# A change to a kernel

A Trainium2 kernel in raw Bass. Each change is traced through the code before it is run; then its result is given, and at the end why.

## The inputs

From the reference program:

~~~python
kernel_name = 'mk_conv_attn_hybrid_d2_conv_nchw256_a6ef21'
~~~

The reference program's inputs, by name, type and shape:

~~~text
x: float32 [4, 256, 64, 64]
L0_conv_Wq: float32 [256, 256]
L0_conv_bq: float32 [256]
L0_conv_Wk: float32 [256, 256]
L0_conv_bk: float32 [256]
L0_conv_Wv: float32 [256, 256]
L0_conv_bv: float32 [256]
L0_conv_Wo: float32 [256, 256]
L0_conv_bo: float32 [256]
L1_attn_Wp: float32 [128, 256]
L1_attn_bp: float32 [128]
L1_attn_Wg: float32 [1, 128]
L1_ffn_router_w: float32 [8, 256]
L1_ffn_w1: float32 [8, 256, 256]
L1_ffn_b1: float32 [8, 256]
L1_ffn_w2: float32 [8, 256, 256]
L1_ffn_b2: float32 [8, 256]
~~~

## The kernel

This version passes the check below. Parts that the changes do not touch are left out, as marked.

~~~python
import concourse.bass as bass
from concourse import mybir
from contextlib import ExitStack
LAG = {"N": -2, "A": -1, "V": -1, "B": 0, "C": 1, "D": 2, "E": 3, "S": 4}
EVERY = {}
def stage_runs(stage, at, blocks):
    return 0 <= at < blocks and at % EVERY.get(stage, 1) == 0
def stage_count(stage, at, blocks):
    return -(-min(max(at, 0), blocks) // EVERY.get(stage, 1))
class Iteration:
    def __init__(self, base, off, blocks):
        self.base, self.off, self.blocks = base, off, blocks
    def runs(self, stage):
        if self.base is not None:
            return True
        return stage_runs(stage, self.off - LAG[stage], self.blocks)
    def block(self, stage):
        at = self.off - LAG[stage]
        return at if self.base is None else self.base * 2 + at
    def pair(self, stage, back=0):
        at = (self.off - LAG[stage] - back) // 2
        return at if self.base is None else self.base + at
    def parity(self, stage):
        return (self.off - LAG[stage]) % 2
    def before(self):
        return Iteration(self.base, self.off - 1, self.blocks)
    def after(self):
        return Iteration(self.base, self.off + 1, self.blocks)
class Signal:
    def __init__(self, sem, order):
        self.sem, self.order = sem, order.split()
    def count(self, it, event):
# ... lines 33 to 40 left out
        for e in self.order:
            lag = LAG[e[0]]
            if it.base is None:
                n += stage_count(e[0], it.off - lag, it.blocks)
            else:
                n += it.off - lag
                slope += 2
        return n if it.base is None else it.base * slope + n
    def wait(self, eng, it, event):
        if it.runs(event[0]):
            eng.wait_ge(self.sem, self.count(it, event))
    def wait_before(self, eng, it, event):
        n = self.count(it, event) - 1
        if it.base is not None or n > 0:
            eng.wait_ge(self.sem, n)
def hybrid(nc, x, wqT, wkT, wvT, wo, bq, bk, bv, bo, wpT, bp, wg, rwT, w1, b1, w2, b2, out):
    f32 = mybir.dt.float32
    f32r = mybir.dt.float32r
    bf16 = mybir.dt.bfloat16
    i32 = mybir.dt.int32
    u32 = mybir.dt.uint32
    ALU = mybir.AluOpType
    ACT = mybir.ActivationFunctionType
    AX = mybir.AxisListType
    P = 128
    NI, C, H, W = x.shape
    CC = C // P
    HW = H * W
    NT = NI * HW
    ROWS = 8
    BT = ROWS * W
    KT = BT // P
    IB = H // ROWS
    NB = NI * IB
    PW = W + 2
    NBR = 4 * PW
    REAL = 4 * W
    VC = KT + 1
    EVERY["V"] = IB
    A = wpT.shape[1]
    E = rwT.shape[1]
    WIN = 64
    SCALE = float(C) ** -0.5
    EPS, TOKEN_EPS = 1e-5, 1e-5
    FAR = 1e30
    CAP = NT + BT
    NJ = 2 * NT // BT + E
    NJ += NJ % 2
    SPARE = NJ - 2 * NT // BT
    ROOM = E * CAP + SPARE * BT
    xv = x.rearrange("i (c p) h w -> p c i (h w)", p=P)
    ov = out.rearrange("i (c p) h w -> p c i (h w)", p=P)
    ctx = ExitStack()
    with ctx:
        def sb(name, shape, dt=f32):
            return ctx.enter_context(nc.sbuf_tensor(name, shape, dt))
        def sem(name):
            return ctx.enter_context(nc.semaphore(name))
        def sig(name, order):
            return Signal(sem(name), order)
        residual_v = nc.dram_tensor("residual", [NB, P, KT * C], f32).ap()
        sent = nc.dram_tensor("sent", [ROOM, C + 2], f32).ap()
        answers = nc.dram_tensor("answers", [2 * NT + 2 * (E + SPARE) * BT, C], f32).ap()
        ident = sb("ident", [P, P])
        group = sb("group", [P, P])
        ones = sb("ones", [P, P])
        onesb = sb("onesb", [P, P], bf16)
        earlier = sb("earlier", [P, P], bf16)
        far2 = sb("far2", [P, NBR])
        edge = sb("edge", [P, 1])
        halves = sb("halves", [P, 2, 4])
        expert_ids = sb("expert_ids", [P, E])
        wqk2 = sb("wqk2", [P, 2, CC, C], f32r)
        wvo2 = sb("wvo2", [P, 2, CC, C + 2], f32r)
        rw_s = sb("rw_s", [P, CC, E])
        band_cur = sb("band_cur", [P, P], f32r)
        band_prev = sb("band_prev", [P, P], f32r)
        r_bias = sb("r_bias", [P, CC, 1])
        q_const = sb("q_const", [P, 1])
        o_bias = sb("o_bias", [P, CC, 1])
        wp_s = sb("wp_s", [P, CC, A])
        bp_s = sb("bp_s", [P, 1])
        wg_s = sb("wg_s", [P, 1])
        tab = sb("tab", [P, 6, CC, NB])
        w1_s = sb("w1_s", [P, E, CC, C], f32r)
        w2_s = sb("w2_s", [P, E, CC, C], f32r)
        rT = sb("rT", [P, 2, 2, CC, BT], f32r)
        band = sb("band", [P, 2, 2, CC, (ROWS + 2) * W], f32r)
        blank = sb("blank", [P, 1, C])
        b2_all = sb("b2_all", [P, E, C])
        b1_all = sb("b1_all", [P, E, CC])
        places = sb("places", [P, NB * KT])
        XROWS = 3
        raw = sb("raw", [P, XROWS, CC, BT + 2 * W])
        expert_f = sb("expert_f", [P, NJ])
        expert_i = sb("expert_i", [P, NJ], i32)
        row_i = sb("row_i", [P, NJ], i32)
        tail_i = sb("tail_i", [P, E], i32)
        tail_id = sb("tail_id", [P, E + SPARE, KT, 2])
        mix = sb("mix", [P, NB * KT, 2])
        base = sb("base", [P, 1, E])
        base0 = sb("base0", [P, 1, E])
        m_bank = [ctx.enter_context(nc.psum_tensor(f"m_bank{i}", [P, 512], f32)) for i in range(4)]
        s_bank = [ctx.enter_context(nc.psum_tensor(f"s_bank{i}", [P, 512], f32)) for i in range(2)]
        t_bank = ctx.enter_context(nc.psum_tensor("t_bank", [P, 512], f32))
        o_bank = ctx.enter_context(nc.psum_tensor("o_bank", [P, 512], f32))
        prep = ExitStack()
        def pb(name, shape, dt=f32):
            return prep.enter_context(nc.sbuf_tensor(name, shape, dt))
        far = pb("far", [P, 4, PW])
        cur_s = pb("cur_s", [P, P])
        prev_s = pb("prev_s", [P, P])
        wqk = pb("wqk", [P, CC, C])
        wvo = pb("wvo", [P, CC, C + 2])
        wq_s = pb("wq_s", [P, CC, C])
        wk_s = pb("wk_s", [P, CC, C])
        wv_s = pb("wv_s", [P, CC, C])
# ... lines 158 to 164 left out
        xs = pb("xs", [P, XR, CC, BT])
# ... lines 166 to 187 left out
        def load_rows(eng, blk):
            img, row, slot = blk // IB, blk % IB, blk % XROWS
            for at, n, r in ((W, BT, row * ROWS), (0, W, (row * ROWS + H - 1) % H),
                             (W + BT, W, (row * ROWS + ROWS) % H)):
                src = xv[:, :, bass.ds(img, 1), bass.ds(r * W, n)]
                eng.dma_start(raw[:, slot, :, at:at + n], src).then_inc(x_in[slot], 16)
        with nc.Block() as block:
            @block.sync
            def _(eng):
# ... lines 197 to 202 left out
                for i in range(XR):
                    eng.dma_start(xs[:, i, :, :], xv[:, :, i // IB, i % IB * BT:(i % IB + 1) * BT])\
                       .then_inc(x_seen[i], 16)
                if NI > 1:
                    with eng.Fori(1, NI) as img:
                        for i in range(XR):
                            eng.wait_ge(x_done[i], img)
                            eng.dma_start(xs[:, i, :, :],
                                          xv[:, :, bass.ds(img, 1), i * BT:(i + 1) * BT])\
# ... lines 212 to 215 left out
            def _(eng):
# ... lines 217 to 239 left out
                eng.iota(places[:, :], pattern=[[2 * BT, NB], [2, KT]], base=0, channel_multiplier=2 * KT,
# ... lines 241 to 343 left out
            def _(eng):
# ... lines 345 to 348 left out
                eng.tensor_copy(bqb[:, :, :], bq_s[:, :, :].broadcast_to([P, CC, P])).then_inc(dve_const, 1)
# ... lines 350 to 354 left out
                if NI > 1:
                    with eng.Fori(1, NI) as img:
                        for i in range(XR):
                            eng.wait_ge(x_seen[i], img * 16 + 16)
                            for c in range(CC):
                                last = eng.bn_stats(stats[:, c, bass.ds(img * IB + i, 1), :], xs[:, i, c, :])
# ... lines 361 to 389 left out
                for c in range(CC):
                    for kind in range(3):
                        for half, src in ((0, s_all), (1, b_all)):
                            last = eng.tensor_copy(
                                tab[:, 2 * kind + half, c, :].rearrange("p (i b) -> p i b", b=IB),
                                src[:, c, :].unsqueeze(2).broadcast_to([P, NI, IB]))
# ... lines 396 to 410 left out
                eng.tensor_scalar(base[:, 0, :], base0[:, 0, :], float(CAP), None, ALU.mult).then_inc(prepared, 1)
# ... lines 412 to 416 left out
        xb = lb("xb", [P, 2, CC, BT])
        vv = lb("vv", [P, 2 * VC, C + 2])
        sm = lb("sm", [P, 2, NBR])
        ex = lb("ex", [P, 2, NBR])
        at = lb("at", [P, 2, 2, P])
        xt = lb("xt", [P, KT, C])
        lowest = lb("lowest", [P, KT])
        qb = lb("qb", [P, KT])
        edge_q = lb("edge_q", [P, KT])
        den = lb("den", [P, KT])
        rden = lb("rden", [P, KT])
        TT = 4
        tt = lb("tt", [P, TT, KT, C])
        bn6 = lb("bn6", [P, 2, KT, 6])
        mv4 = lb("mv4", [P, 2, KT, 2])
        ve = lb("ve", [P, 2, KT])
        mean_rs = lb("mean_rs", [P, KT])
        rs = lb("rs", [P, 2, KT])
        xn1 = lb("xn1", [P, KT, C + 2])
        xn1T = lb("xn1T", [P, CC, BT])
        pT = lb("pT", [P, BT])
        eg = lb("eg", [P, KT])
        gg = lb("gg", [P, KT])
        wx = lb("wx", [P, 2, 2, KT, C + 2], f32r)
        wden = lb("wden", [P, KT])
        tn = lb("tn", [P, 2, KT, C + 2])
        tnT = lb("tnT", [P, CC, BT])
        logit = lb("logit", [P, KT, E])
        best = lb("best", [P, KT, 8])
        besti = lb("besti", [P, KT, 8], u32)
        down = lb("down", [P, KT, 8])
        e8 = lb("e8", [P, KT, 8])
        zsum = lb("zsum", [P, KT, 1])
        p12 = lb("p12", [P, KT, 2])
        psum2 = lb("psum2", [P, KT, 1])
        idf = lb("idf", [P, KT, 2])
        hot = lb("hot", [P, 2, KT, E])
        chosen = lb("chosen", [P, KT, E], bf16)
        where = lb("where", [P, KT, E])
        prod = lb("prod", [P, 2, KT, E])
        slotf = lb("slotf", [P, 2, KT])
        slot_s = lb("slot_s", [P, 2, 2, KT], i32)
        jvec = lb("jvec", [P, NJ])
        count = lb("count", [P, E])
        counti = lb("counti", [P, E], i32)
        tiles_of = lb("tiles_of", [P, E])
        upto = lb("upto", [P, E, E])
        ends = lb("ends", [P, E])
        past = lb("past", [P, NJ, E])
        hop = lb("hop", [P, E])
        hops = lb("hops", [P, NJ, E])
        row_f = lb("row_f", [P, NJ])
        tables = sem("tables")
        split = sem("split")
        split_h = sem("split_h")
        w_late = sem("w_late")
        tails = sem("tails")
        zeroed = sem("zeroed")
        tailed = sem("tailed")
        jiota = sem("jiota")
        JOBS = ("BX01 VV0 AV1 AR0 AR1 Dtr01 Epos Dtr23 Ctr01 Ctr23 Drouter Cproj AV4 Cgate AV2 AV3 Cwin0 "
                "Cwin1 Cwin2 BX23 Cwin3").split()
        bank_of = {job: i % 4 for i, job in enumerate(j for j in JOBS if j != "VV0")}
        bank_of["VV0"] = bank_of["AV1"]
        orders = [" ".join(j for j in JOBS if bank_of[j] == i) for i in range(4)]
        full = [sig(f"full{i}", orders[i]) for i in range(4)]
        taken = [sig(f"taken{i}", orders[i]) for i in range(4)]
        s_full = [sig(f"s_full{i}", f"BS{i} BS{i + 2}") for i in range(2)]
        s_taken = [sig(f"s_taken{i}", f"BS{i} BS{i + 2}") for i in range(2)]
        tiles = lambda s: " ".join(f"{s}{k}" for k in range(KT))
        at_full = sig("at_full", tiles("BAT"))
        at_taken = sig("at_taken", tiles("BAT"))
        o_full = sig("o_full", tiles("BAV"))
        t_ready = sig("t_ready", tiles("Bt"))
        exp_ready = sig("exp_ready", tiles("BE"))
        qb_ready = sig("qb_ready", "Aqs Aqb")
        rden_ready = sig("rden_ready", tiles("Brd"))
        ln1_step = sig("ln1_step", "Cst1 Cag1 Cve1 Cms1")
        ln2_step = sig("ln2_step", "Dve2 Dtn Cst2 Cag2")
        xn1_ready = sig("xn1_ready", "Cxn1")
        root = sig("root", "Drs2 Crs1")
        gate_step = sig("gate_step", "Cg1 Cg")
        wx_high = sig("wx_high", tiles("Cwh"))
        wx_ready = sig("wx_ready", tiles("Cwx"))
        high = sig("high", "Ah0 Ah1")
        band_high = sig("band_high", "Nbh")
        band_ready = sig("band_ready", "Abl")
        wden_ready = sig("wden_ready", tiles("Cwd"))
        sum_ready = sig("sum_ready", "DR")
        route = sig("route", "Eidf Ehot EM Ewhere Ebase Ez Eprod Ezi Eslotf Ep "
                             "Esl Eps Epm Epi Emix Dbest Dbesti Ddown")
        rexp = sig("rexp", "Ee")
        main_ready = sig("main_ready", "Nmain")
        halo_ready = sig("halo_ready", "Nhalo")
        xb_ready = sig("xb_ready", "Axb")
        sum_out = [sem(f"sum_out{i}") for i in range(TT)]
        scattered = [sem(f"scattered{i}") for i in range(2)]
        cleared = sem("cleared")
        def alone(eng, *waits):
            for s, v in waits:
                eng.wait_ge(s, v)
            eng.sem_inc(passed, 1)
        def iterations(eng, body):
            for off in range(-2, NB + 4):
                body(Iteration(None, off, NB))
        def value_slot(blk, j):
            if j == 0 and blk % IB:
                blk, j = blk - 1, VC - 1
            return blk % 2 * VC + j
        def column(ap, at):
            return ap[:, at:at + 1] if isinstance(at, int) else ap[:, bass.ds(at, 1)]
        flat = "p a b -> p (a b)"
        w1l, w2l = w1_s, w2_s
        w1h = rT[:, :, :, :, :].rearrange("p a h c t -> p (a h c t)")\
            .rearrange("p (e c n) -> p e c n", e=E, c=CC)
        w2h = band[:, :, :, :, :].rearrange("p a h c t -> p (a h c t)")[:, 0:E * CC * C]\
            .rearrange("p (e c n) -> p e c n", e=E, c=CC)
        def upper_parts(eng, e):
            eng.activation(w1h[:, e, :, :].rearrange(flat), w1_s[:, e, :, :].rearrange(flat).bitcast(f32), ACT.Copy)
            eng.activation(w2h[:, e, :, :].rearrange(flat), w2_s[:, e, :, :].rearrange(flat).bitcast(f32), ACT.Copy)\
               .then_inc(split_h, 1)
        def lower_parts(eng, e):
            eng.wait_ge(split_h, e + 1)
            eng.tensor_tensor(w1l[:, e, :, :], w1_s[:, e, :, :].bitcast(f32), w1h[:, e, :, :].bitcast(f32),
                              ALU.subtract)
            eng.tensor_tensor(w2l[:, e, :, :], w2_s[:, e, :, :].bitcast(f32), w2h[:, e, :, :].bitcast(f32),
# ... lines 543 to 549 stand in the diff
            def _(eng):
                eng.wait_ge(prepared, 1)
                def body(it):
                    two = it.before().before()
                    if two.runs("N") and two.block("N") + XROWS < NB:
                        main_ready.wait(eng, two, "Nmain")
                        halo_ready.wait(eng, two, "Nhalo")
                        xb_ready.wait(eng, it.before(), "Axb")
                        load_rows(eng, two.block("N") + XROWS)
                    if it.base is None and it.off == 0:
                        for dst, src in ((w1_s, w1), (w2_s, w2)):
                            for c in range(CC):
                                eng.dma_start(dst[:, :, c, :].bitcast(f32),
                                              src[:, c * P:(c + 1) * P, :].rearrange("e p n -> p e n"))\
                                   .then_inc(w_experts, 16)
                        eng.dma_start(b2_all[:, :, :].rearrange("p e c -> p (e c)"),
                                      b2.rearrange("e c -> (e c)").partition_broadcast(P)).then_inc(w_late, 16)
                        eng.dma_start(b1_all[:, :, :], b1).then_inc(w_late, 16)
                    if it.base is None and it.off == 3:
                        eng.wait_ge(zeroed, 2)
                        eng.wait_ge(tailed, 1)
                        for i in range(SPARE):
                            fill_rows(eng, E * CAP + i * BT, E + i)
                    prior = it.before()
                    if prior.runs("D"):
                        blk = prior.block("D")
                        sum_ready.wait(eng, prior, "DR")
                        eng.dma_start(residual_v[bass.ds(blk, 1), :, :], tt[:, blk % TT, :, :].rearrange(flat))\
                           .then_inc(sum_out[blk % TT], 16)
                iterations(eng, body)
                eng.wait_ge(tables, 1)
                for e in range(E // 2):
                    fill_rows(eng, eng.value_load(tail_i[0:1, e:e + 1], min_val=0, max_val=E * CAP), e)
                for i in range(TT):
                    eng.wait_ge(sum_out[i], 16 * (NB // TT))
                eng.wait_ge(w_late, 32)
            @block.tensor
            def _(eng):
                eng.wait_ge(prepared, 1)
                eng.wait_ge(cleared, 5)
                def begin(it, job):
                    taken[bank_of[job]].wait_before(eng, it, job)
                    return m_bank[bank_of[job]]
                def end(last, job):
                    last.then_inc(full[bank_of[job]].sem, 1)
                def moved(it, job):
                    taken[bank_of[job]].wait(eng, it, job)
                def exact(dst, lhs, rhs):
                    passes = [(c, i, j) for c in range(CC) for i, j in ((0, 0), (0, 1), (1, 0))]
                    for n, (c, i, j) in enumerate(passes):
                        last = eng.matmul(dst, lhs(i, c), rhs(j, c), start=(n == 0), stop=(n == len(passes) - 1))
                    return last
                def logits(it, k):
                    par = it.parity("B")
                    if k == 0:
                        moved(it.before(), "AR0")
                        moved(it.before(), "AR1")
                    s_taken[k % 2].wait_before(eng, it, f"BS{k}")
                    bank = s_bank[k % 2]
                    last = exact(bank[:, 0:REAL], lambda h, c: rT[:, par, h, c, k * P:(k + 1) * P],
                                 lambda h, c: band[:, par, h, c, k * P:k * P + REAL])
                    last.then_inc(s_full[k % 2].sem, 1)
                def attend(it, k):
                    par = it.parity("B")
                    exp_ready.wait(eng, it, f"BE{k}")
                    at_taken.wait_before(eng, it, f"BAT{k}")
                    for j in range(2):
                        last = eng.transpose(t_bank[:, j * P:(j + 1) * P], ex[:, k % 2, j * P:(j + 1) * P],
                                             ident[:, :])
                    last.then_inc(at_full.sem, 1)
                def weigh(it, k):
                    par = it.parity("B")
                    at_taken.wait(eng, it, f"BAT{k}")
                    t_ready.wait_before(eng, it, f"Bt{k}")
                    if k == 0:
                        moved(it.before(), "VV0")
                        for j in range(1, VC):
                            moved(it.before(), f"AV{j}")
                    for j in range(2):
                        last = eng.matmul(o_bank[:, 0:C], at[:, k % 2, j, :],
                                          vv[:, value_slot(it.block("B"), k + j), 0:C],
                                          start=(j == 0), stop=(j == 1))
                    last.then_inc(o_full.sem, 1)
                def transposed(it, job, src, k0, per_tile):
                    bank = begin(it, job)
                    for k in (k0, k0 + 1):
                        for c in range(CC):
                            col = (k - k0) * C + c * P if per_tile else c * 2 * P + (k - k0) * P
                            last = eng.transpose(bank[:, col:col + P], src(k, c), ident[:, :])
# ... lines 639 to 646 left out
                def queries(it, co):
# ... lines 648 to 651 left out
                    end(exact(bank[:, :], lambda h, c: wqk2[:, h, c, co * P:(co + 1) * P],
                              lambda h, c: band[:, par, h, c, W:W + BT]), f"AR{co}")
# ... lines 654 to 771 left out
            def _(eng):
# ... lines 773 to 817 left out
                def main_rows(it):
# ... lines 819 to 822 left out
                    for cc in range(CC):
                        last = eng.activation(
                            normed[:, cc, W:W + BT], raw[:, slot, cc, W:W + BT], ACT.Identity,
# ... lines 826 to 848 left out
                def x_biased(it):
                    par, slot = it.parity("A"), it.block("A") % XROWS
                    for cc in range(CC):
                        last = eng.activation(xb[:, par, cc, :], raw[:, slot, cc, W:W + BT], ACT.Identity,
                                              bias=o_bias[:, cc, :])
                    last.then_inc(xb_ready.sem, 1)
                def body(it):
# ... lines 856 to 864 left out
                    if it.runs("V"):
                        value_taken(it, 0)
                    if b:
                        take_at(it, 0)
                    if a:
                        value_taken(it, 1)
                        query_taken(it, 0)
                    if b:
                        expo(it, 1)
                    if a:
                        query_taken(it, 1)
                    if c:
                        gated_rows(it)
                    if d:
                        tokens_taken(it, 0)
                        tokens_taken(it, 2)
                    if b:
                        take_at(it, 1)
                    if c:
                        gated_taken(it, 0)
                        gated_taken(it, 2)
                    if b:
                        expo(it, 2)
                    if n:
                        band_upper(it)
                    if c:
                        projected(it)
                    if b:
                        expo(it, 3)
                        take_at(it, 2)
                    if c:
                        gates_taken(it)
                    if a:
                        value_taken(it, 4)
                    if c:
                        gated_upper(it, 0)
                        gated_upper(it, 1)
                        gated_upper(it, 2)
                        gated_upper(it, 3)
                    if a:
                        value_taken(it, 2)
                        value_taken(it, 3)
                    if b:
                        x_taken(it, 2)
                    if a:
                        x_biased(it)
                    if b:
                        take_at(it, 3)
                    if it.off == NB:
                        eng.wait_ge(w_experts, 16 * 2 * CC)
                        s_full[1].wait(eng, it.before(), "BS3")
                    if NB <= it.off < NB + 2:
                        for x in range((it.off - NB) * (E // 2), (it.off - NB + 1) * (E // 2)):
                            upper_parts(eng, x)
                iterations(eng, body)
                eng.wait_ge(tables, 1)
                for e in range(E // 2, E):
                    fill_rows(eng, eng.value_load(tail_i[0:1, e:e + 1], min_val=0, max_val=E * CAP), e)
            @block.vector
            def _(eng):
                eng.wait_ge(prepared, 1)
                eng.memset(xn1[:, :, :], 0.0).then_inc(cleared, 1)
                eng.memset(tail_id[:, :, :, :], 0.0).then_inc(zeroed, 1)
                eng.memset(blank[:, :, :], 0.0).then_inc(zeroed, 1)
                eng.wait_ge(cleared, 1)
                for i in range(2):
                    eng.tensor_copy(sm[:, i, REAL:NBR], far2[:, REAL:NBR]).then_inc(cleared, 1)
                eng.wait_ge(cleared, 3)
                eng.memset(xn1[:, :, C:C + 1], 1.0).then_inc(cleared, 1)
                eng.memset(besti[:, :, :].rearrange(flat), 0).then_inc(cleared, 1)
                def done(sgn, last):
                    last.then_inc(sgn.sem, 1)
                def step(it, sgn, event, last):
                    last.then_inc(sgn.sem, 1)
                    sgn.wait(eng, it, event)
                def statistics(it, n):
                    blk = it.block("C" if n == 0 else "C")
                    for k in range(KT):
                        last = eng.bn_stats(bn6[:, n, k, :], tt[:, blk % TT, k, :])
                    last.then_inc((ln1_step, ln2_step)[n].sem, 1)
                def aggregates(it, n):
                    ln = (ln1_step, ln2_step)[n]
                    if n == 0:
                        alone(eng, (ln.sem, ln.count(it, "Cst1")))
                    else:
                        alone(eng, (ln.sem, ln.count(it, "Cst2")))
                    for k in range(KT):
                        last = eng.bn_aggr(mv4[:, n, k, :], bn6[:, n, k, :])
                    done(ln, last)
                def variance(it, n):
                    if n == 0:
                        ln1_step.wait(eng, it, "Cag1")
                    else:
                        ln2_step.wait(eng, it.before(), "Cag2")
                    done((ln1_step, ln2_step)[n], eng.tensor_scalar(ve[:, n, :], mv4[:, n, :, 1], TOKEN_EPS, None, ALU.add))
                def mean_scaled(it):
                    root.wait(eng, it, "Crs1")
                    done(ln1_step, eng.scalar_tensor_tensor(mean_rs[:, :], mv4[:, 0, :, 0], -1.0, rs[:, 0, :],
                                                            ALU.mult, ALU.mult))
                def scaled(it):
                    pd = it.parity("D")
                    if it.block("D") >= 2:
                        eng.wait_ge(scattered[pd], it.pair("D") * (32 * KT))
                    root.wait(eng, it, "Drs2")
                    for k in range(KT):
                        last = eng.tensor_scalar(tn[:, pd, k, 0:C], tt[:, it.block("D") % TT, k, :], mv4[:, 1, k, 0:1],
                                                 rs[:, 1, k:k + 1], ALU.subtract, ALU.mult)
                    done(ln2_step, last)
                def query_bias(it):
                    at_ = it.after()
                    for i in range(2):
                        s_taken[i].wait(eng, at_.before(), f"BS{i + 2}")
                    for j in range(1, VC):
                        taken[bank_of[f"AV{j}"]].wait(eng, at_.before(), f"AV{j}")
                    taken[bank_of["VV0"]].wait(eng, at_.before(), "VV0")
# ... lines 980 to 1037 left out
                def windowed(it, k):
                    i = bank_of[f"Cwin{k}"]
                    row = tt[:, it.block("C") % TT, k, :]
                    wden_ready.wait(eng, it, f"Cwd{k}")
                    eng.scalar_tensor_tensor(row, m_bank[i][:, 0:C], wden[:, k:k + 1], row, ALU.mult, ALU.add)\
# ... lines 1043 to 1049 left out
                def best_of(it):
# ... lines 1051 to 1062 left out
                    done(route, eng.tensor_tensor(down[:, :, :], best[:, :, :],
                                                  best[:, :, 0:1].broadcast_to([P, KT, 8]), ALU.subtract))
                def choices(it):
                    route.wait(eng, it.before(), "Dbesti")
                    step(it, route, "Eidf", eng.tensor_copy(idf[:, :, :], besti[:, :, 0:2]))
                    for j in range(2):
                        last = eng.tensor_tensor(hot[:, j, :, :],
                                                 expert_ids[:, :].unsqueeze(1).broadcast_to([P, KT, E]),
                                                 idf[:, :, j:j + 1].broadcast_to([P, KT, E]), ALU.is_equal)
                    step(it, route, "Ehot", last)
                    done(route, eng.tensor_tensor(chosen[:, :, :], hot[:, 0, :, :], hot[:, 1, :, :], ALU.add))
                def placed(it):
                    i = bank_of["Epos"]
                    full[i].wait(eng, it, "Epos")
                    step(it, route, "Ewhere", eng.tensor_tensor(where[:, :, :],
                                                  m_bank[i][:, 0:KT * E].rearrange("p (a b) -> p a b", b=E),
                                                  base[:, :, :].broadcast_to([P, KT, E]), ALU.add))
# ... lines 1080 to 1083 left out
                def sending(it):
# ... lines 1085 to 1095 left out
                    done(route, eng.tensor_tensor(p12[:, :, :], e8[:, :, 0:2],
                                                  zsum[:, :, :].broadcast_to([P, KT, 2]), ALU.mult))
# ... lines 1098 to 1100 left out
                    eng.tensor_copy(tn[:, pe, :, C], places[:, bass.ds(blk * KT, KT)])
# ... lines 1102 to 1109 left out
                    done(route, eng.tensor_tensor(mix[:, bass.ds(blk * KT, KT), :], p12[:, :, :],
                                                  psum2[:, :, :].broadcast_to([P, KT, 2]), ALU.mult))
                def body(it):
# ... lines 1113 to 1130 left out
                    if it.off == NB + 1:
# ... lines 1132 to 1151 left out
                    if it.off == NB + 1:
# ... lines 1153 to 1197 left out
                follow(eng.tensor_copy(tail_i[:, :], base[:, 0, :]))
                follow(eng.scalar_tensor_tensor(count[:, :], base0[:, 0, :], -float(CAP), base[:, 0, :],
                                              ALU.mult, ALU.add))
                follow(eng.tensor_scalar(count[:, :], count[:, :], float(BT - 1), None, ALU.add))
                follow(eng.tensor_copy(counti[:, :], count[:, :]))
                follow(eng.tensor_scalar(counti[:, :], counti[:, :], BT.bit_length() - 1, None,
                                       ALU.arith_shift_right))
                follow(eng.tensor_copy(tiles_of[:, :], counti[:, :]))
                follow(eng.tensor_tensor(upto[:, :, :], expert_ids[:, :].unsqueeze(2).broadcast_to([P, E, E]),
                                       expert_ids[:, :].unsqueeze(1).broadcast_to([P, E, E]), ALU.is_ge))
                follow(eng.tensor_tensor(upto[:, :, :], upto[:, :, :],
                                       tiles_of[:, :].unsqueeze(1).broadcast_to([P, E, E]), ALU.mult))
                follow(eng.reduce_sum(ends[:, :], upto[:, :, :], AX.X))
                eng.wait_ge(jiota, 1)
                follow(eng.tensor_tensor(past[:, :, :], jvec[:, :].unsqueeze(2).broadcast_to([P, NJ, E]),
                                       ends[:, :].unsqueeze(1).broadcast_to([P, NJ, E]), ALU.is_ge))
                follow(eng.tensor_scalar(hop[:, :], tiles_of[:, :], -float(BT), float(CAP), ALU.mult, ALU.add))
                follow(eng.tensor_tensor(hops[:, :, :], past[:, :, :],
                                       hop[:, :].unsqueeze(1).broadcast_to([P, NJ, E]), ALU.mult))
                eng.reduce_sum(expert_f[:, :], past[:, :, :], AX.X)
                follow(eng.reduce_sum(row_f[:, :], hops[:, :, :], AX.X))
                follow(eng.scalar_tensor_tensor(row_f[:, :], jvec[:, :], float(BT), row_f[:, :], ALU.mult, ALU.add))
# ... lines 1220 to 1225 left out
            def _(eng):
# ... lines 1227 to 1231 left out
                eng.iota(tail_id[:, :, :, 0], pattern=[[2 * BT, E + SPARE], [2, KT]], base=2 * NT,
# ... lines 1233 to 1237 left out
                def send(it, k0, k1):
# ... lines 1239 to 1241 left out
                    for k in range(k0, k1):
                        for j in range(2):
                            eng.indirect_dma_start(
                                sent, bass.IndirectOffsetOnAxis(slot_s[:, par, j, k:k + 1], 0),
                                tn[:, par, k, :], None).then_inc(scattered[par], 16)
                def summed(it):
                    rows = tt[:, it.block("D") % TT, :, :]
                    ln2_step.wait(eng, it, "Dtn")
                    eng.tensor_tensor(rows, rows, tn[:, it.parity("D"), :, 0:C], ALU.add).then_inc(sum_ready.sem, 1)
                def halo_rows(it):
# ... lines 1252 to 1258 left out
                    for kind, at_ in ((0, 0), (2, W + BT)):
                        for cc in range(CC):
                            last = eng.tensor_scalar(
                                normed[:, cc, at_:at_ + W], raw[:, slot, cc, at_:at_ + W],
# ... lines 1263 to 1280 left out
                    if d:
                        power(it, 1)
                    if c:
                        power(it, 0)
                    if d:
                        summed(it)
                    if n:
                        halo_rows(it)
                iterations(eng, body)
                for i in range(2):
                    eng.wait_ge(scattered[i], 32 * KT * (NB // 2))
        loop1.close()
        loop2 = ExitStack()
        def eb(name, shape, dt=f32):
            return loop2.enter_context(nc.sbuf_tensor(name, shape, dt))
        XIN = 3
        YB = 3
        xin = eb("xin", [P, XIN, KT, C + 2])
        dest = eb("dest", [P, 4, KT])
        dest_i = eb("dest_i", [P, YB, KT], i32)
        xh = eb("xh", [P, 2, CC, BT], f32r)
        xl = eb("xl", [P, 2, CC, BT], f32r)
        hid = eb("hid", [P, CC, BT])
        hh = eb("hh", [P, 2, CC, BT], f32r)
        hl = eb("hl", [P, 2, CC, BT], f32r)
        yy = eb("yy", [P, YB, KT, C])
        w1hs = eb("w1hs", [P, 2, CC, C], f32r)
        w1ls = eb("w1ls", [P, 2, CC, C], f32r)
        b1s = eb("b1s", [P, 2, CC])
        LAG.update(L=-3, X=-2, H=0, Y=1)
        xT_full = [sig(f"xT_full{i}", f"Xt{i}") for i in range(2)]
        xh_ready = [sig(f"xh_ready{i}", f"Xh{i}") for i in range(2)]
        xl_ready = [sig(f"xl_ready{i}", f"Xl{i}") for i in range(2)]
        h_full = [sig(f"h_full{i}", f"Hf{i}") for i in range(2)]
        hid_ready = [sig(f"hid_ready{i}", f"Hg{i}") for i in range(2)]
        hh_ready = [sig(f"hh_ready{i}", f"Hh{i}") for i in range(2)]
        hl_ready = [sig(f"hl_ready{i}", f"Hl{i}") for i in range(2)]
        y_full = [sig(f"y_full{i}", f"Yf{i}") for i in range(2)]
        y_taken = [sig(f"y_taken{i}", f"Yt{i}") for i in range(2)]
        w_ready = sig("w_ready", "Hw")
        dest_ready = sig("dest_ready", "Xd")
        dest_int = sig("dest_int", "Yd")
        rows_in = [sem(f"rows_in{i}") for i in range(XIN)]
        rows_out = [sem(f"rows_out{i}") for i in range(YB)]
        xT_bank, h_bank, y_bank = m_bank[0:2], m_bank[2:4], s_bank
        def tiles_loop(eng, n, body):
            for off in range(-3, n + 2):
                body(Iteration(None, off, n))
        def entry(eng, table, at, top):
            src = table[0:1, at:at + 1] if isinstance(at, int) else table[0:1, bass.ds(at, 1)]
            return eng.value_load(src, min_val=0, max_val=top)
        def rows_of(dram, row):
            return dram[bass.ds(row, BT), :].rearrange("(p k) c -> p (k c)", k=KT)
# ... lines 1334 to 1340 stand in the diff
                        row = entry(eng, row_i, it.block("L"), ROOM - BT)
                        user = it.before().before()
                        if user.runs("X"):
                            alone(eng, (dest_ready.sem, dest_ready.count(user, "Xd")))
                        xT_full[0].wait(eng, user, "Xt0")
                        xT_full[1].wait(eng, user, "Xt1")
                        eng.dma_start(xin[:, slot, :, :].rearrange(flat), rows_of(sent, row))\
                           .then_inc(rows_in[slot], 16)
                tiles_loop(eng, NJ, body)
            @block.gpsimd
            def _(eng):
                def body(it):
                    if it.runs("Y"):
                        slot = it.block("Y") % YB
                        alone(eng, (dest_int.sem, dest_int.count(it, "Yd")),
                              *((y.sem, y.count(it, f"Yt{i}")) for i, y in enumerate(y_taken)))
                        for k in range(KT):
                            eng.indirect_dma_start(
                                answers, bass.IndirectOffsetOnAxis(dest_i[:, slot, k:k + 1], 0),
                                yy[:, slot, k, :], None).then_inc(rows_out[slot], 16)
                tiles_loop(eng, NJ, body)
                for i in range(YB):
                    eng.wait_ge(rows_out[i], 16 * KT * ((NJ - i + YB - 1) // YB))
            @block.tensor
            def _(eng):
                eng.wait_ge(split, E)
                def turn(it):
                    slot = it.block("X") % XIN
                    eng.wait_ge(rows_in[slot], it.block("X") // XIN * 16 + 16)
                    for c in range(CC):
                        xl_ready[c].wait_before(eng, it, f"Xl{c}")
                        for k in range(KT):
                            last = eng.transpose(xT_bank[c][:, k * P:(k + 1) * P],
                                                 xin[:, slot, k, c * P:(c + 1) * P], ident[:, :])
                        last.then_inc(xT_full[c].sem, 1)
                def first(it, f):
                    par = it.parity("H")
                    if f == 0:
                        w_ready.wait(eng, it, "Hw")
                        for c in range(CC):
                            xl_ready[c].wait(eng, it.before().before(), f"Xl{c}")
                    hid_ready[f].wait_before(eng, it, f"Hg{f}")
                    fs = slice(f * P, (f + 1) * P)
                    n = 0
                    for c in range(CC):
                        for w, xx in ((w1hs, xh), (w1hs, xl), (w1ls, xh)):
                            last = eng.matmul(h_bank[f][:, :], w[:, par, c, fs], xx[:, par, c, :],
                                              start=(n == 0), stop=(n == 3 * CC - 1))
                            n += 1
                    last.then_inc(h_full[f].sem, 1)
                def second(it, half, e):
                    par = it.parity("Y")
                    if half == 0:
# ... lines 1394 to 1396 left out
                    for k in range(2):
                        ts = slice((2 * half + k) * P, (2 * half + k + 1) * P)
                        n = 0
                        for f in range(CC):
                            for hx, w in ((hh, w2h), (hh, w2l), (hl, w2h)):
                                rhs = w[:, bass.ds(e, 1), f, :].rearrange("p e c -> p (e c)")
# ... lines 1403 to 1419 left out
            def _(eng):
                eng.wait_ge(split, E)
                def body(it):
                    after = it.after()
                    if after.runs("H"):
# ... lines 1425 to 1427 left out
                        eng.activation(w1hs[:, par, :, :].rearrange(flat),
                                       w1h[:, bass.ds(e, 1), :, :].rearrange("p e a b -> p (e a b)"), ACT.Copy)
                        eng.activation(w1ls[:, par, :, :].rearrange(flat),
                                       w1l[:, bass.ds(e, 1), :, :].rearrange("p e a b -> p (e a b)"), ACT.Copy)
                        eng.activation(b1s[:, par, :], b1_all[:, bass.ds(e, 1), :].rearrange("p e a -> p (e a)"),
# ... lines 1433 to 1453 left out
            def _(eng):
                def body(it):
# ... lines 1456 to 1461 left out
                    if it.runs("X"):
                        par, at_ = it.parity("X"), it.block("X")
                        slot = at_ % XIN
                        eng.wait_ge(rows_in[slot], at_ // XIN * 16 + 16)
                        dest_int.wait(eng, it.before(), "Yd")
                        eng.scalar_tensor_tensor(dest[:, at_ % 4, :], xin[:, slot, :, C + 1], column(expert_f, at_),
# ... lines 1468 to 1479 left out
                    if it.runs("Y"):
# ... lines 1481 to 1484 left out
                        for half in range(2):
                            y_full[half].wait(eng, it, f"Yf{half}")
                            eng.tensor_tensor(yy[:, slot, 2 * half:2 * half + 2, :],
                                              y_bank[half][:, :].rearrange("p (k c) -> p k c", k=2),
                                              b2_all[:, bass.ds(e, 1), :].broadcast_to([P, 2, C]),
# ... lines 1490 to 1501 left out
        fin = cb("fin", [P, 2, CC, BT])
# ... lines 1503 to 1510 left out
        with nc.Block() as block:
            @block.sync
            def _(eng):
                def body(it):
                    if it.runs("G"):
# ... lines 1516 to 1519 left out
                        at_ = it.block("G")
                        eng.dma_start(got[:, par, :, :, :].rearrange("p k j c -> p (k j c)"),
                                      answers[bass.ds(at_ * (2 * BT), 2 * BT), :].rearrange(
                                          "(p n) c -> p (n c)", p=P)).then_inc(got_in[par], 16)
                        eng.dma_start(res[:, par, :, :].rearrange(flat),
                                      residual_v[bass.ds(it.block("G"), 1), :, :]).then_inc(res_in[par], 16)
                tiles_loop(eng, NB, body)
            @block.vector
            def _(eng):
                def body(it):
                    if it.runs("K"):
                        par, at_ = it.parity("K"), it.block("K") * KT
                        tot_ready.wait(eng, it.before(), "Kt")
                        share_ready.wait(eng, it.before(), "Ks")
                        eng.tensor_copy(share[:, :, :], mix[:, bass.ds(at_, KT), :]).then_inc(share_ready.sem, 1)
# ... lines 1535 to 1565 left out
            def _(eng):
                def body(it):
                    if it.runs("K"):
# ... lines 1569 to 1577 left out
                        dst = ov[:, :, bass.ds(blk // IB, 1), bass.ds(blk % IB * BT, BT)]
# ... lines 1579 to 1584 left out
def kernel(x, L0_conv_Wq, L0_conv_bq, L0_conv_Wk, L0_conv_bk, L0_conv_Wv, L0_conv_bv, L0_conv_Wo, L0_conv_bo,
# ... lines 1586 to 1602 left out
    for name in _INS:
        a = np.ascontiguousarray(given[name])
        arrays[f"in_{name}"] = a
        args[name] = nc.dram_tensor(f"in_{name}", a.shape, mybir.dt.from_np(a.dtype), kind="ExternalInput").ap()
    shape = arrays["in_x"].shape
    args["out"] = nc.dram_tensor("out_x", shape, mybir.dt.float32, kind="ExternalOutput").ap()
# ... lines 1609 to 1611 left out
~~~

## The check

Each version is built for the chip and then run in the instruction-level simulator with its race detector on. The run must end, and the outputs must be finite and agree with the reference within bounds. A version can fail by a data race, a semaphore race, a deadlock, NaN or inf, wrong values, a read of memory that it has not written, or a refusal by the build. The simulator fills memory that was never written with NaN and refuses most reads of bytes that still belong to an earlier tile.

## Change 1, to the kernel above

~~~diff
--- before.py
+++ after.py
@@ -543,7 +543,6 @@
                               ALU.subtract).then_inc(split, 1)
         def fill_rows(eng, row, number):
             rows = sent[bass.ds(row, BT), :].rearrange("(p k) c -> p k c", k=KT)
-            eng.dma_start(rows[:, :, 0:C], blank[:, :, :].broadcast_to([P, KT, C])).then_inc(tails, 16)
             eng.dma_start(rows[:, :, C:C + 2], tail_id[:, number, :, :]).then_inc(tails, 16)
         with nc.Block() as block:
             @block.sync
@@ -1334,7 +1333,7 @@
         with nc.Block() as block:
             @block.sync
             def _(eng):
-                eng.wait_ge(tails, 32 * (E + SPARE))
+                eng.wait_ge(tails, 16 * (E + SPARE))
                 def body(it):
                     if it.runs("L"):
                         slot = it.block("L") % XIN
~~~

### Trace

1. Hunk 1 deletes, in `fill_rows`, the DMA from `blank` into columns 0:C of BT rows of `sent`, with its `tails` increment of 16. The `tail_id` DMA into columns C:C+2 stays. Hunk 2 lowers the sync wait in the tile block from `32 * (E + SPARE)` to `16 * (E + SPARE)`. Touched: DRAM tensor `sent`, semaphore `tails`, SBUF `blank`. No shape or bank changes.

2. Does the new count fit? Callers of `fill_rows`: the sync queue at `it.off == 3`, `for i in range(SPARE)`, gives SPARE calls; sync after the loop, `for e in range(E // 2)`; the ACT-side queue, `for e in range(E // 2, E)`. The total is E + SPARE calls. Each call now holds one DMA adding 16, so the final value is 16 * (E + SPARE). The wait equals the whole total, so it passes only when every one of these DMAs has landed, which is the rule the Trainium skill states in "DMA: Bandwidth & Descriptors": only the full increment means all data landed. No hang and no early pass from this count.

3. Do waits that belonged to the removed DMA now dangle? Sync still does `eng.wait_ge(zeroed, 2)`, and Vector still raises `zeroed` twice, for `tail_id` and for `blank`. Both memsets stay. The wait is met. `blank` becomes a written buffer without a printed reader, which does no harm.

4. Does the removal leave two writers of one row unordered? The remaining DMA writes columns C:C+2 from the tail row, while the scatter `send` writes whole rows of C + 2 for real tokens at `slot_s`. The tail row comes from `tail_i`, copied from `base` after the last block, so it lies past an expert's tokens. The spare rows begin at `E * CAP`, past every expert region. The deletion only removes an access, so no new race arises here.

5. Who now writes columns 0:C of the padding rows? `sent` is `nc.dram_tensor("sent", [ROOM, C + 2], f32)`, with no input kind. The printed writers are `send`, for real tokens only, and `fill_rows`, now columns C:C+2 only. For an expert with n tokens, the tile count is ceil(n / BT), from `count + BT - 1` shifted right. With n = BT + 10, say, two tiles are read, and BT - 10 rows of the second have no token. Their columns 0:C have no printed writer.

6. Are those rows read? The load is `eng.dma_start(xin[:, slot, :, :].rearrange(flat), rows_of(sent, row))`, where `rows_of` takes BT rows with all C + 2 columns. First job: row of the first non-empty expert, mostly real tokens. Some middle job is an expert's last tile, padded unless its n is an exact multiple of BT. Last jobs: `NJ = 2 * NT // BT + E`, rounded up to even, and SPARE = NJ - 2*NT//BT is at least E. If all counts were multiples of BT, real tiles would number 2*NT/BT and SPARE jobs would be left over; with remainders there are padded tiles. Both cases read rows whose columns 0:C nobody wrote. The mapping of jobs past the end to spare rows is partly in left out lines; the padded case does not need it.

7. What do these values do? `sent` starts as NaN, so `xin` receives NaN in padding rows. The tensor queue runs `eng.transpose(xT_bank[c]..., xin[:, slot, k, c*P:(c+1)*P], ident)`, so NaN enters PSUM, then `xh`, `xl`, the `first` matmul, the hidden activation, `second` and `yy`.

8. Could the NaN stay out of `out`? Each token is its own column in `first` and its own row in `second`, so NaN keeps to padding tokens if the transpose merely moves data. `tail_id` starts at base 2*NT, so these answers scatter to rows at or past 2*NT. The final stage reads `answers[bass.ds(at_ * (2 * BT), 2 * BT), :]` for at_ below NB, that is rows below 2*NT. The output itself may therefore be finite and right.

9. That does not close the matter. Step 7 puts NaN through PE, ACT and Vector on every schedule, and the check counts it as a failure on the way. The deleted zeros were the line that kept these lanes finite.

10. Weighing: count, order and dangling waits hold. The certain fault is unwritten columns of `sent` read as NaN into the expert matmuls. It is a read of never written DRAM by nature, but appears as NaN in computation. Forecast: NaN on the way, with a small chance that isolated padding goes unnoticed.

Verdict before the run: it produces NaN or inf (chance of passing: 12 in 100).

### Result

The version produced NaN or inf.

~~~text
NonfiniteError: sent has 27136 nan elements, 20.54263565891473%
~~~

## Trying a fix

Steps 5 to 7 found this: columns 0:C of the padding rows in `sent` have no writer once hunk 1 deletes the `blank` DMA. The 27136 nan elements at 20.54 percent are out of 132096, which fits 512 rows of 258: 106 rows of 256 unwritten columns. A repair has to give those columns finite values before the load. Keeping one DMA and 16 per call, it has to write whole rows.

~~~diff
--- before.py
+++ after.py
@@ -127,5 +127,4 @@
         rT = sb("rT", [P, 2, 2, CC, BT], f32r)
         band = sb("band", [P, 2, 2, CC, (ROWS + 2) * W], f32r)
-        blank = sb("blank", [P, 1, C])
         b2_all = sb("b2_all", [P, E, C])
         b1_all = sb("b1_all", [P, E, CC])
@@ -137,5 +136,5 @@
         row_i = sb("row_i", [P, NJ], i32)
         tail_i = sb("tail_i", [P, E], i32)
-        tail_id = sb("tail_id", [P, E + SPARE, KT, 2])
+        tail_id = sb("tail_id", [P, KT, C + 2 * (E + SPARE)])
         mix = sb("mix", [P, NB * KT, 2])
         base = sb("base", [P, 1, E])
@@ -544,5 +543,5 @@
         def fill_rows(eng, row, number):
             rows = sent[bass.ds(row, BT), :].rearrange("(p k) c -> p k c", k=KT)
-            eng.dma_start(rows[:, :, C:C + 2], tail_id[:, number, :, :]).then_inc(tails, 16)
+            eng.dma_start(rows[:, :, :], tail_id[:, :, 2 * number:2 * number + C + 2]).then_inc(tails, 16)
         with nc.Block() as block:
             @block.sync
@@ -924,6 +923,6 @@
                 eng.wait_ge(prepared, 1)
                 eng.memset(xn1[:, :, :], 0.0).then_inc(cleared, 1)
-                eng.memset(tail_id[:, :, :, :], 0.0).then_inc(zeroed, 1)
-                eng.memset(blank[:, :, :], 0.0).then_inc(zeroed, 1)
+                eng.memset(tail_id[:, :, C:C + 2 * (E + SPARE)], 0.0).then_inc(zeroed, 1)
+                eng.memset(tail_id[:, :, 0:C], 0.0).then_inc(zeroed, 1)
                 eng.wait_ge(cleared, 1)
                 for i in range(2):
@@ -1229,5 +1228,6 @@
                          allow_small_or_imprecise_dtypes=True).then_inc(jiota, 1)
                 eng.wait_ge(zeroed, 2)
-                eng.iota(tail_id[:, :, :, 0], pattern=[[2 * BT, E + SPARE], [2, KT]], base=2 * NT,
+                eng.iota(tail_id[:, :, C:C + 2 * (E + SPARE)].rearrange("p k (n j) -> p k n j", j=2)[:, :, :, 0],
+                         pattern=[[2, KT], [2 * BT, E + SPARE]], base=2 * NT,
                          channel_multiplier=2 * KT, allow_small_or_imprecise_dtypes=True).then_inc(tailed, 1)
                 def power(it, n):
~~~

Each call now writes all C + 2 columns with one DMA, so `16 * (E + SPARE)` still fits. A window for `number` ends in its own id pair; before it stand zeros and smaller ids, all finite, and padding answers stay at or past row 2*NT. `zeroed` still reaches 2, with the id part first. The main risk is SBUF space, a few KiB more per partition, and then the left-out end of the iota. Passing is likely. Chance of passing: 77 in 100.

The patched version was refused by the build.

~~~text
AssertionError: ran out of SBUF while allocating tensor row_f (dt.float32[128, 72]); need 288B, have 224B (base=229120, top=229344)
  line 1608, in kernel: hybrid(nc, **args)
  line 467, in hybrid: row_f = lb("row_f", [P, NJ])
  line 414, in lb: return loop1.enter_context(nc.sbuf_tensor(name, shape, dt))
~~~

### A second try, on top of the first

The run does not refute the first cause: the build stopped before `sent` was loaded, so the patch fell short on SBUF space. `row_f`, the last `lb` tensor, needs 288 bytes and has 224, a shortage of 64. NJ is 72, so E is at most 72 and `hops` has room for E rows. The widened `tail_id` keeps C more columns in each of KT strips, more than dropping `blank` gave back. A repair has to free 64 bytes in that scope. `upto` holds E by E floats and is finished at `reduce_sum(ends...)`, before `hops` is first written, and every step there goes through `follow`. Its values can therefore stand in `hops[:, 0:E, :]`. Narrowing `tail_id` instead would take the filler away.

~~~diff
--- before.py
+++ after.py
@@ -460,5 +460,4 @@
         counti = lb("counti", [P, E], i32)
         tiles_of = lb("tiles_of", [P, E])
-        upto = lb("upto", [P, E, E])
         ends = lb("ends", [P, E])
         past = lb("past", [P, NJ, E])
@@ -1202,9 +1201,9 @@
                                        ALU.arith_shift_right))
                 follow(eng.tensor_copy(tiles_of[:, :], counti[:, :]))
-                follow(eng.tensor_tensor(upto[:, :, :], expert_ids[:, :].unsqueeze(2).broadcast_to([P, E, E]),
+                follow(eng.tensor_tensor(hops[:, 0:E, :], expert_ids[:, :].unsqueeze(2).broadcast_to([P, E, E]),
                                        expert_ids[:, :].unsqueeze(1).broadcast_to([P, E, E]), ALU.is_ge))
-                follow(eng.tensor_tensor(upto[:, :, :], upto[:, :, :],
+                follow(eng.tensor_tensor(hops[:, 0:E, :], hops[:, 0:E, :],
                                        tiles_of[:, :].unsqueeze(1).broadcast_to([P, E, E]), ALU.mult))
-                follow(eng.reduce_sum(ends[:, :], upto[:, :, :], AX.X))
+                follow(eng.reduce_sum(ends[:, :], hops[:, 0:E, :], AX.X))
                 eng.wait_ge(jiota, 1)
                 follow(eng.tensor_tensor(past[:, :, :], jvec[:, :].unsqueeze(2).broadcast_to([P, NJ, E]),
~~~

The `w1h` view of `rT` holds E * CC * C floats, which points to E = 8, so `upto` frees 256 bytes against the 64 short. All uses of `hops` in the printed code follow the last read of the borrowed rows. No count changes. The later scopes allocate less than this one as far as printed. What remains open is the full-row DMA and the iota view, which the build had not reached. Chance of passing: 84 in 100.

The patched version passed the check.

The pass confirms one full-row DMA per `fill_rows` call, the 16-per-call count and `upto`'s values held in `hops`; the patched version was not run on a chip. The patch cures the fault. It gives up all-zero padding, since from number 1 on the rows carry smaller ids in columns 0:C, and takes more SBUF for `tail_id`. Deleting `blank` guessed that no left-out line uses it; the end of the iota, left out of the listing, stands in the first try's diff. The second try took `follow`, whose definition is left out, to order each step after the one before. No printed place needs the same mending.

## Why change 1 failed

The deciding rule, that never-written memory holds NaN, is the check's own. Before the change, the `blank` DMA in `fill_rows` and the wait on `tails` kept padding finite before the load. The first try, not the change, failed on space: persistent and `loop1` tensors share each partition's 224 KiB, as the Trainium skill's "SBUF — State Buffer" gives it.

Chip harm is unclear: padding ids start at `base=2 * NT`, outside the rows finally read, but the lines finishing `dest` are left out.

The trace in hindsight. Step 5 decided it, with step 6 supplying the reader.

Step 9 is false: "puts NaN through PE, ACT and Vector on every schedule". The message names `sent` itself, so the run stopped, likely at the DMA load, before any NaN from `sent` reached the engines. Step 7 goes wrong at the same point where it says that `xin` receives NaN and that it enters PSUM. Step 10 errs in the same way with "appears as NaN in computation": the NaN was reported in `sent`, not in a computed value.

The spare half of step 6 rested in part on left-out lines; a tile with only some rows bad is the padded kind. The runs do not settle step 8's doubt whether `out` would have stayed right with NaN in the padding. The patched version passed with step 2's wait count unchanged.

To carry over. When a change drops a fill of padding, check whether a later load reads the whole row or tile, and who else writes those bytes. Padding whose results are discarded still fails this check if a DMA load reads it unwritten, as here. A repair that widens a buffer also has to fit the fullest scope.
